# A change to a kernel

A Trainium2 kernel in raw Bass for eight cores. Each change is traced through the code before it is run; then its result is given, and at the end why.

## The inputs

The reference program's inputs, by name, type and shape, before any split over the cores:

~~~text
x: float32 [32, 56, 128]
ctx_768: float32 [32, 1500, 96]
g_xattn: float32 [1]
g_ffn: float32 [1]
L0_xattn_Wq: float32 [128, 128]
L0_xattn_bq: float32 [128]
L0_xattn_Wk: float32 [96, 128]
L0_xattn_bk: float32 [128]
L0_xattn_Wv: float32 [96, 128]
L0_xattn_bv: float32 [128]
L0_xattn_Wo: float32 [128, 128]
L0_xattn_bo: float32 [128]
L0_ffn_Wg: float32 [128, 8]
L0_ffn_bg: float32 [8]
L0_ffn_W1: float32 [8, 128, 512]
L0_ffn_b1: float32 [8, 512]
L0_ffn_W2: float32 [8, 512, 128]
L0_ffn_b2: float32 [8, 128]
~~~

## The kernel

This version passes the check below. Parts that the changes do not touch are left out, as marked.

~~~python
from contextlib import ExitStack
import numpy as np
import concourse.bass as bass
from concourse import mybir
F32 = mybir.dt.float32
F32R = mybir.dt.float32r
ALU = mybir.AluOpType
ACT = mybir.ActivationFunctionType
AX_X = mybir.AxisListType.X
NCORES = 8
P = 128
BATCHES, NQ, D = 32, 56, 128
NK, KD = 1500, 96
HEADS = 16
NE, HID = 8, 512
B = BATCHES // NCORES
TILES = 2
TP = B * NQ // TILES
TOK = B * NQ
HD = D // HEADS
QUADS = 4
QH = HEADS // QUADS
QR = QH * HD
SL = HID // P
NU = NE * SL
KEY_COLS = {"wk": D, "ident": P}
QUERY_COLS = {"wq": D, "bq": 1, "head_mask": HEADS, "quad_mask": QH, "wv": D}
LATER_COLS = {"gate_in": 2, "bo": D, "wo": D, "wg": NE, "bg": NE, "b1": NU, "b2": D, "lower": NE * NE}
def columns(table):
    at, found = 0, {}
    for name, width in table.items():
        found[name] = (at, at + width)
        at += width
    return found, at
KEY_AT, KEY_W = columns(KEY_COLS)
QUERY_AT, QUERY_W = columns(QUERY_COLS)
LATER_AT, LATER_W = columns(LATER_COLS)
def gated_xattn_moe(nc, x, ctxT_in, key_in, query_in, later_in, W1, W2, out):
    CR = KD + 1
    SCALE = float(HD) ** -0.5
    LN_EPS, GATE_EPS = 1e-5, 1e-12
    EULER = float(np.e)
    KT = 12
    KP = NK // KT
    GT = 4
    NG = KT // GT
    CK = GT * KP
    HQ = HEADS * NQ
    HALF = HQ // 2
    QN = QH * NQ
    SR = 3 * QR
    KS = SR + 1
    MT = HQ // P
    MN = MT * NG
    MH = -(-HALF // P)
    PAIRS = HEADS // 2
    PQ = 2 * NQ
    VW = 32
    VC = 2 * HD + 1
    J, R = 4, 2
    TOP = 2
    SLOTS = 5
    STEPS = 2 * KT
    GROUP = 6
    LAG = 2 * SLOTS
    SB, MB = 3, 3
    EARLY = 7
    SECOND_MAX = [(m, m + 1, g) for g in range(NG) for m in range(MH, MT)]
    MAX_JOBS = [[(m, m + 2, g) for g in range(NG) for m in range(0, MH, 2)] + SECOND_MAX]
    MAX_JOBS += [[(m, m + 1, g) for g in range(NG) for m in range(MH)] + SECOND_MAX] * (B - 1)
    FRONT = [("max", 0, 0), ("query", 1), ("max", 0, 1), ("key", 0, 2), ("max", 0, 2), ("value", 0, 0),
             ("max", 0, 3), ("select",), ("max", 0, 4), ("value", 0, 1), ("max", 0, 5), ("value", 0, 2),
             ("key", 1, 0), ("row", 0, 0), ("key", 1, 1)]
    KEYS_BY_ACT = 2
    FRONT_BANKS = {("key", 0, 0): "pv", ("key", 0, 1): "second", ("key", 0, 2): "pv", ("value", 0, 1): "pv",
                   ("key", 1, 0): "first", ("key", 1, 1): "pv"}
    WARM, WARM_COLS = 6, 208
    WORK = [
        ("m", "mv", "mm", "mvm", "", "m", "mk", "mmm", "wr", "cm", "", "mmv", "m", "cm", "mckm", "m", "wmm",
         "k", "m", "mm", "wr", "mm", "m", "k"),
        ("", "mm", "mwm", "", "mvmm", "", "", "mv", "mc", "c", "mmwrm", "mm", "", "kmc", "", "m", "wm", "m",
         "km", "mm", "", "rmw", "", "k"),
        ("m", "mm", "vmw", "mv", "m", "mm", "r", "wa", "m", "", "d", "mm", "pm", "wm", "", "v", "mm", "", "v",
         "", "wy", "rm", "", "m"),
        ("tm", "ml", "", "w", "mm", "", "m", "mw", "g", "gg", "hr", "h", "g", "w", "g", "h", "", "h", "", "h",
         "", "s", "whb", "h")]
    GW = SL * TP
    GATE_STEPS = 16
    FIRST_PAIRS = len(MAX_JOBS[0]) - len(SECOND_MAX)
    assert KT * KP == NK and MT * P == HQ and TILES * TP == TOK and TP == 2 * NQ
    with ExitStack() as stack:
        def sb(name, shape, dt=F32):
            return stack.enter_context(nc.sbuf_tensor(name, shape, dt))
        def psum(name, shape):
            return stack.enter_context(nc.psum_tensor(name, shape, F32))
        def sem(name):
            return stack.enter_context(nc.semaphore(name))
        work_ps = psum("work_ps", [P, SB + MB, 512])
        scores_ps, max_ps = work_ps[:, 0:SB], work_ps[:, SB:SB + MB]
        pv_ps = psum("pv_ps", [P, 512])
        misc_ps = psum("misc_ps", [P, 512])
        key_w = sb("key_w", [P, KEY_W])
        query_w = sb("query_w", [P, QUERY_W])
        later = sb("later", [P, LATER_W])
        def part_of(packed, table, name):
            return packed[:, table[name][0]:table[name][1]]
        wk_rows, ident = part_of(key_w, KEY_AT, "wk")[0:CR], part_of(key_w, KEY_AT, "ident")
        wq, bq_c, head_mask, quad_mask, wv = (part_of(query_w, QUERY_AT, n) for n in QUERY_COLS)
        wv_rows = wv[0:CR]
        gate_in, bo_b, wo, wg, bg_b, b1_cols, b2_rows, lower = (
# ... lines 111 to 123 left out
        q_full = sb("q_full", [P, TOK])
        q_round = sb("q_round", [P, TOK], F32R)
# ... lines 126 to 139 left out
        select = key_l[1][:].rearrange("p t k -> p (t k)")[:, 0:5 * QUADS * QR].rearrange(
            "p (g k r) -> p g k r", g=QUADS, k=5)
# ... lines 142 to 149 left out
        prob = [prob_all[0:KP, k] for k in range(SLOTS)]
        warm = prob_all[:, 0, 0:512]
        acc = sb("acc", [P, R, 2, TP])
        den_inv = sb("den_inv", [TP, HEADS])
        heads = sb("heads", [TP, D])
        headsT = sb("headsT", [P, TP])
        x_bo = sb("x_bo", [TP, TILES, D])
        x1 = sb("x1", [TP, TILES, D])
        xn2 = sb("xn2", [TP, D])
        x2T = sb("x2T", [P, TOK])
        w1 = sb("w1", [P, NE, HID])
        w2 = sb("w2", [P, NE, HID])
        gelu = [ctx_gelu[:].rearrange("p (e q) -> p e q", e=NE),
                val_gelu[:].rearrange("p (e q) -> p e q", e=NE)]
        gatesT = sb("gatesT", [P, TOK])
        x_out = sb("x_out", [TP, TILES, D])
        logit = sb("logit", [TP, NE])
        lexp = sb("lexp", [TP, NE])
        gates_all = sb("gates_all", [TP, TILES, P])
        rank = sb("rank", [TP, NE])
        lmax = sb("lmax", [TP, 1])
        lsum = sb("lsum", [TP, 1])
        cmp_gt = sb("cmp_gt", [TP, NE, NE])
        cmp_eq = sb("cmp_eq", [TP, NE, NE])
        table_warm = sb("table_warm", [P, 1])
        x_loaded = sem("x_loaded")
        key_w_loaded = sem("key_w_loaded")
        query_w_loaded = sem("query_w_loaded")
        later_loaded = sem("later_loaded")
        ctx_loaded = [sem(f"ctx_loaded{k}") for k in range(2)]
        ctx_part = [sem(f"ctx_part{g}") for g in range(NG)]
        ctx_ones_loaded = sem("ctx_ones_loaded")
        w1_loaded = sem("w1_loaded")
        w2_loaded = sem("w2_loaded")
        k_copied = [[sem(f"k{k}_half{n}_copied") for n in range(2)] for k in range(2)]
        k_part_copied = [sem(f"k_part{g}_copied") for g in range(NG)]
        out_stored = sem("out_stored")
        consts_ready = sem("consts_ready")
        first_ones_ready = sem("first_ones_ready")
        ones_copied = sem("ones_copied")
        val_ones_ready = sem("val_ones_ready")
# ... lines 191 to 200 left out
        ln_rstd = [sem(f"ln{n}_rstd") for n in (1, 2)]
        ln_done = [sem(f"ln{n}_done") for n in (1, 2)]
        xn_transposed = sem("xn_transposed")
        xnT_copied = sem("xnT_copied")
        q_projected = sem("q_projected")
        q_copied = [sem(f"q_tile{t}_copied") for t in range(TILES)]
        q_selected = sem("q_selected")
        q_mix_copied = sem("q_mix_copied")
        q_rounded = sem("q_rounded")
# ... lines 210 to 212 left out
        q_quad_ready = sem("q_quad_ready")
# ... lines 214 to 217 left out
        k_projected = sem("k_projected")
        first_h_ready = sem("first_h_ready")
# ... lines 220 to 256 left out
        def units_of(b):
            return STEPS * (b + 1)
        kinds = {
            "m": [("max", b, i) for b in range(B) for i in range(len(MAX_JOBS[b]))][FIRST_PAIRS:],
            "r": [("row", b, n) for b in range(B) for n in range(2)][1:],
            "k": [("key", b, g) for b in range(B) for g in range(NG)][NG + 2:],
            "v": [("value", b, g) for b in range(B) for g in range(NG)][NG:],
            "w": [("weigh", k) for k in range(len(units) // GROUP - 1)],
            "h": [("hidden", e) for e in range(EARLY)],
            "c": [("round", b, g) for b in range(2, B) for g in range(NG)],
            "g": [("gate", i) for i in range(3, GATE_STEPS, 3)],
            "a": [("acc",)], "d": [("heads",)], "p": [("project",)], "y": [("apply",)], "t": [("tokens",)],
            "l": [("logits",)], "s": [("gates",)], "b": [("biases",)]}
        taken = {letter: iter(jobs) for letter, jobs in kinds.items()}
        steps = {(b, step): [next(taken[letter]) for letter in WORK[b][step]]
                 for b in range(B) for step in range(STEPS)}
        def jobs_after(u):
            return steps[units[u][0], u % STEPS]
        order = [("key", 0, 0), ("key", 0, 1)] + FRONT
        for u in range(len(units)):
            order += jobs_after(u)
        max_order = [job[1:] for job in order if job[0] == "max"]
        assert all(order.count(job) == 1 for jobs in kinds.values() for job in jobs)
        late = list(range(EARLY, NE))
        def rows_of(b):
            return 2 * (b + 1)
        def read_of(job):
            if job[0] == "key":
                return k_full_ready, NG * job[1] + job[2] + 1
            if job[0] == "value":
                return val_copied, NG * job[1] + job[2] + 1
            if job[0] == "row":
                return rows_placed, 2 * job[1] + job[2] + 1
            return {"acc": (heads_ready, 1), "heads": (headsT_copied, 1), "project": (x1_ready, 1),
                    "tokens": (x2T_ready, 1), "logits": (gate_step, 1), "gates": (gates_copied, 1),
                    "biases": (biases_added, 1)}[job[0]]
        def max_size(b, i):
            return MAX_JOBS[b][i][1] - MAX_JOBS[b][i][0]
        def maxes_before(b):
            return sum(len(jobs) for jobs in MAX_JOBS[:b])
# ... lines 297 to 299 left out
        for job, k in max_at.items():
            if max_size(*job) == 2:
                max_slot[job] = SB - 1 + 2 * (k % 2)
            else:
                max_slot[job] = SB + singles % MB
                singles += 1
            used = range(max_slot[job], max_slot[job] + max_size(*job))
# ... lines 307 to 311 left out
        for job in order:
# ... lines 313 to 316 left out
        def bank_of(job):
            return {"misc": misc_ps, "pv": pv_ps, "first": scores_ps[:, 0], "second": scores_ps[:, 1]}[FRONT_BANKS.get(job, "misc")]
        def x_bank(t):
            return misc_ps[:, t * TP:(t + 1) * TP]
        def query_bank(t):
            return scores_ps[:, 0, 0:TP] if t == 0 else misc_ps[:, TOK:TOK + TP]
        def max_banks(b, i):
            return work_ps[:, max_slot[b, i]:max_slot[b, i] + max_size(b, i), 0:CK]
        def keys_copied(b, n):
            return k_copied[b % 2][n], 16 * 3 * (QUADS // 2) * (b // 2 + (n == 1 or b % 2 == 1))
        def prob_of(u):
            return prob[u // 2 % SLOTS][:, u % 2 * HALF:(u % 2 + 1) * HALF]
        def second_bank(k):
            return work_ps[0:TP, (2, 5, 3, 4)[k] if k < 4 else 5 - k % 2, 0:D]
        def hidden_bank(t, e):
            return max_ps[:, e % MB] if t == 0 else work_ps[:, e % 4]
        block = stack.enter_context(nc.Block())
        @block.sync
        def _(sp):
            def load_ctx(b):
                if b == 3:
                    sp.wait_ge(k_projected, NG * 2)
                    sp.wait_ge(val_done, NG * 2)
                sp.dma_start(ctxT[b % 2][0:KD], ctxT_in[b][0:KD].rearrange("c (t p) -> c t p", p=KP)
                             ).then_inc(ctx_loaded[b % 2], 16)
            def load_ctx_ones(k):
                sp.dma_start(ctxT[k][KD:CR], ctxT_in[k][KD:CR].rearrange("c (t p) -> c t p", p=KP)
                             ).then_inc(ctx_ones_loaded, 16)
            def copy_key_rows(b, g, tiles, copied):
                for n, part in enumerate((key_h[b % 2], key_l[b % 2], key_h[b % 2])):
                    sp.dma_start(keys[n * QR:(n + 1) * QR, b % 2, g, tiles].bitcast(F32),
                                 part[g * QR:(g + 1) * QR, tiles].bitcast(F32)).then_inc(copied, 16)
            def copy_keys(b):
                sp.wait_ge(k_l_ready, NG * (b + 1))
                for g in range(QUADS):
                    if b >= 2 and g % 2 == 0:
                        sp.wait_ge(scored, STEPS * (b - 2) + KT * (g // 2 + 1))
                    copy_key_rows(b, g, slice(0, KT), k_copied[b % 2][g // 2])
            def load_weights(src, dst, quarter, loaded):
                experts = slice(2 * quarter, 2 * quarter + 2)
                sp.dma_start(dst[:, experts], src[:, experts]).then_inc(loaded, 16)
            sp.dma_start(x_nat[:], x).then_inc(x_loaded, 16)
            for g in range(NG):
                sp.dma_start(ctxT[0][0:KD, GT * g:GT * g + GT],
                             ctxT_in[0][0:KD, g * CK:(g + 1) * CK].rearrange("c (t p) -> c t p", p=KP)
                             ).then_inc(ctx_part[g], 16)
                if g == 0:
                    for k in range(2):
                        load_ctx_ones(k)
            sp.dma_start(later[:], later_in).then_inc(later_loaded, 16)
            load_ctx(1)
            sp.wait_ge(first_ones_ready, 2)
            for k, first in ((0, 2), (1, 0), (1, 2)):
                sp.dma_start(keys[SR:KS, k, first:first + 2].bitcast(F32), keys[SR:KS, 0, 0:2].bitcast(F32)
                             ).then_inc(ones_copied, 16)
            for g in range(NG):
                sp.wait_ge(k_l_ready, g + 1)
                for quad in range(QUADS // 2):
                    copy_key_rows(0, quad, slice(GT * g, GT * g + GT), k_part_copied[g])
            for quad in range(QUADS // 2, QUADS):
                copy_key_rows(0, quad, slice(0, KT), k_copied[0][1])
            copy_keys(1)
            load_ctx(3)
            copy_keys(2)
            for n in range(4):
                load_weights(W1, w1, n, w1_loaded)
            copy_keys(3)
            for n in range(4):
                load_weights(W2, w2, n, w2_loaded)
            for t in range(TILES):
                sp.wait_ge(summed, NE * (t + 1))
                sp.dma_start(out[:, t], x_out[:, t]).then_inc(out_stored, 16)
            sp.wait_ge(out_stored, 16 * TILES)
        @block.gpsimd
        def _(pool):
            def root(n, t):
                pool.wait_ge(ln_eps[n], t + 1)
                nc.gpsimd.tensor_tensor(out=rstd[n][:, t:t + 1], in0=var_eps[n][:, t:t + 1], in1=minus_half[:, t:t + 1],
                                        op=ALU.pow).then_inc(ln_rstd[n], 1)
            def spread_heads(b, n):
                tokens = slice(b * NQ, (b + 1) * NQ)
                heads8 = slice(n * HEADS // 2, (n + 1) * HEADS // 2)
                if b >= 2:
                    pool.wait_ge(max_reduced, maxes_before(b - 1))
                nc.gpsimd.tensor_tensor(
                    out=q_h[b % 2][:, heads8, :],
                    in0=q_full[:, tokens].rearrange("p (a q) -> p a q", a=1).to_broadcast([P, HEADS // 2, NQ]),
                    in1=head_mask[:, heads8].rearrange("p (h a) -> p h a", a=1).to_broadcast([P, HEADS // 2, NQ]),
                    op=ALU.mult).then_inc(q_h_ready, 1)
            def spread_quads(b):
                tokens = slice(b * NQ, (b + 1) * NQ)
                if b >= 2:
                    pool.wait_ge(scored, units_of(b - 2))
                else:
                    pool.wait_ge(q_mix_copied, QUADS // 2)
                for g in range(QUADS):
                    last = nc.gpsimd.tensor_tensor(
                        out=q_quad[b % 2][0:3 * QR, g].rearrange("p (h q) -> p h q", q=NQ),
                        in0=q_mix[:, g:g + 1, tokens].to_broadcast([3 * QR, QH, NQ]),
                        in1=quad_mask[0:3 * QR].rearrange("p (h a) -> p h a", a=1).to_broadcast([3 * QR, QH, NQ]),
                        op=ALU.mult)
                last.then_inc(q_quad_ready, 1)
            def gate_exponentials(t):
                pool.wait_ge(gate_step, GATE_STEPS * t + 3)
                nc.gpsimd.tensor_tensor(out=lexp[:], in0=euler[:], in1=logit[:], op=ALU.pow).then_inc(gate_exp, 1)
            def value_ones(k):
                nc.gpsimd.memset(val[k][:, :, :, HD * 2:VC], 1.0).then_inc(val_ones_ready, 1)
            def split_high(b, g):
                i = NG * b + g
                pool.wait_ge(k_full_ready, i + 1)
                if b >= 2 and g == 0:
                    for n in range(b == 2, 2):
                        pool.wait_ge(*keys_copied(b - 2, n))
                    for part_copied in k_part_copied:
                        pool.wait_ge(part_copied, 16 * 3 * QUADS // 2)
                    pool.wait_ge(max_reduced, maxes_before(b - 1))
                nc.gpsimd.tensor_tensor(out=key_h[b % 2][:, GT * g:GT * g + GT].rearrange("c t p -> c (t p)"),
                                        in0=key_full[:, i % NG], in1=zero[:].to_broadcast([P, CK]), op=ALU.add
                                        ).then_inc(k_h_ready, 1)
            def split_low(b, g):
                i = NG * b + g
                tiles = slice(GT * g, GT * g + GT)
                if b < KEYS_BY_ACT:
                    pool.wait_ge(first_h_ready, i + 1)
                    pool.wait_ge(k_full_ready, i + 1)
                else:
                    pool.wait_ge(k_h_ready, i - NG * KEYS_BY_ACT + 1)
                nc.gpsimd.tensor_tensor(out=key_l[b % 2][:, tiles].rearrange("c t p -> c (t p)"),
                                        in0=key_full[:, i % NG],
                                        in1=key_h[b % 2][:, tiles].rearrange("c t p -> c (t p)").bitcast(F32),
                                        op=ALU.subtract).then_inc(k_l_ready, 1)
            def ctx_low(b, g):
                i = NG * (b - 2) + g
                pool.wait_ge(ctx_h_ready, i + 1)
                if i >= 2:
                    pool.wait_ge(k_projected, 2 * NG + i - 1)
                nc.gpsimd.tensor_tensor(out=ctx_l[:, i % 2],
                                        in0=ctxT[b % 2][:, GT * g:GT * g + GT].rearrange("c t p -> c (t p)"),
                                        in1=ctx_h[:, i % 2].bitcast(F32), op=ALU.subtract).then_inc(ctx_l_ready, 1)
            nc.gpsimd.memset(warm, 0.0).then_inc(warm_ready, 1)
            nc.gpsimd.memset(minus_half[:], -0.5).then_inc(consts_ready, 1)
            nc.gpsimd.memset(euler[:], EULER).then_inc(consts_ready, 1)
            nc.gpsimd.memset(zero[:], 0.0).then_inc(consts_ready, 1)
            nc.gpsimd.memset(gates_all[:], 0.0).then_inc(consts_ready, 1)
            nc.gpsimd.memset(select.bitcast(F32), 0.0).then_inc(select_zeros_ready, 1)
            nc.gpsimd.memset(neg_max[:].bitcast(F32), 0.0).then_inc(neg_zeros_ready, 1)
            pool.wait_ge(consts_ready, 4)
            for t in range(TILES):
                root(0, t)
            pool.wait_ge(query_w_loaded, 16)
            value_ones(0)
            value_ones(1)
            pool.wait_ge(q_copied[0], 1)
            spread_heads(0, 1)
            split_low(0, 0)
            split_low(0, 1)
            pool.wait_ge(q_rounded, 1)
            nc.gpsimd.tensor_tensor(out=q_low[:], in0=q_full[:], in1=q_round[:].bitcast(F32), op=ALU.subtract
                                    ).then_inc(q_split, 1)
            split_low(0, 2)
            spread_quads(0)
            spread_heads(1, 0)
            for g in range(NG):
                split_low(1, g)
            nc.gpsimd.tensor_tensor(out=wk_h[:], in0=wk_rows, in1=zero[0:CR].to_broadcast([CR, D]), op=ALU.add
                                    ).then_inc(wk_h_ready, 1)
            pool.wait_ge(wk_h_ready, 1)
            nc.gpsimd.tensor_tensor(out=wk_l[:], in0=wk_rows, in1=wk_h[:].bitcast(F32), op=ALU.subtract
                                    ).then_inc(wk_l_ready, 1)
            spread_heads(1, 1)
            ctx_low(2, 0)
            spread_quads(1)
            ctx_low(2, 1)
            for n in range(2):
                spread_heads(2, n)
            split_high(2, 0)
            split_low(2, 0)
            ctx_low(2, 2)
            for g in range(1, NG):
                split_high(2, g)
                split_low(2, g)
            spread_quads(2)
            ctx_low(3, 0)
            ctx_low(3, 1)
            for n in range(2):
                spread_heads(3, n)
            split_high(3, 0)
            split_low(3, 0)
            ctx_low(3, 2)
            for g in range(1, NG):
                split_high(3, g)
                split_low(3, g)
            pool.wait_ge(bo_ready, 1)
            nc.gpsimd.tensor_tensor(out=x_bo[:], in0=x_nat[:],
                                    in1=bo_gated[:].rearrange("p (a d) -> p a d", a=1).to_broadcast([TP, TILES, D]),
                                    op=ALU.add).then_inc(x_bo_ready, 1)
            spread_quads(3)
            for t in range(TILES):
                root(1, t)
                gate_exponentials(t)
        @block.scalar
        def _(act):
            act.dma_start(key_w[:], key_in).then_inc(key_w_loaded, 16)
            act.dma_start(query_w[:], query_in).then_inc(query_w_loaded, 16)
            def key_job(b, g):
                i = NG * b + g
                bank = bank_of(("key", b, g))
                act.wait_ge(k_projected, i + 1)
                if b < KEYS_BY_ACT:
                    nc.scalar.activation(key_h[b][:, GT * g:GT * g + GT],
                                         bank[:, 0:CK].rearrange("c (t p) -> c t p", p=KP),
                                         ACT.Copy).then_inc(first_h_ready, 1)
                    if i == 0:
                        copy_xnT(1)
                if b >= 1:
                    act.wait_ge(k_l_ready, i - NG + 1)
                nc.scalar.activation(key_full[:, i % NG], bank[:, 0:CK], ACT.Copy).then_inc(k_full_ready, 1)
            def copy_xnT(t):
                act.wait_ge(xn_transposed, t + 1)
                nc.scalar.activation(xnT[:, t * TP:(t + 1) * TP], x_bank(t), ACT.Copy
                                     ).then_inc(xnT_copied, 1)
            def row_job(b, n):
                first, end = ((0, MH), (MH, MT))[n]
                act.wait_ge(max_transposed, 2 * b + n + 1)
                if b >= 2:
                    act.wait_ge(scored, units_of(b - 2))
                nc.scalar.activation(q_quad[b % 2][SR:KS].rearrange("p g n -> p (g n)")[:, first * P:end * P],
                                     misc_ps[0:KS - SR, 0:(end - first) * P], ACT.Copy).then_inc(rows_placed, 1)
            def round_ctx(b, g):
                i = NG * (b - 2) + g
                act.wait_ge(ctx_loaded[b % 2], 16 * ((b + 1) // 2))
                if i >= 2:
                    act.wait_ge(k_projected, 2 * NG + i - 1)
                nc.scalar.activation(ctx_h[:, i % 2], ctxT[b % 2][:, GT * g:GT * g + GT].rearrange("c t p -> c (t p)"),
                                     ACT.Copy).then_inc(ctx_h_ready, 1)
            def value_job(b, g):
                act.wait_ge(val_done, NG * b + g + 1)
                nc.scalar.activation(val[b % 2][:, GT * g:GT * g + GT, :, 0:2 * HD],
                                     bank_of(("value", b, g))[0:KP].rearrange("k (t p d) -> k t p d", t=GT, d=2 * HD),
                                     ACT.Copy).then_inc(val_copied, 1)
            def finish_acc(b):
                act.wait_ge(pv_done, units_of(b))
                if b == 2:
                    act.wait_ge(acc_transposed, 1)
                half = slice((b % 2) * NQ, (b % 2 + 1) * NQ)
                nc.scalar.activation(acc[:].rearrange("p r a q -> p (r a) q")[:, :, half],
                                     pv_ps[:, 0:R * PQ].rearrange("p (n q) -> p n q", q=NQ),
                                     ACT.Copy).then_inc(acc_copied, 1)
            def do(job):
                if job[0] == "key":
                    key_job(*job[1:])
                elif job[0] == "value":
                    value_job(*job[1:])
                elif job[0] == "row" and job[1] >= 1:
                    row_job(*job[1:])
                elif job[0] == "round":
                    round_ctx(*job[1:])
                elif job[0] == "weigh" and GROUP * (job[1] + 1) % STEPS == 0:
                    finish_acc(GROUP * (job[1] + 1) // STEPS - 1)
            act.wait_ge(key_w_loaded, 16)
            act.wait_ge(select_zeros_ready, 1)
            ident_quads = ident.rearrange("p (g a r) -> p g a r", g=QUADS, a=1)
            nc.scalar.activation(select[:, :, 0:2], ident_quads.to_broadcast([P, QUADS, 2, QR]), ACT.Copy)
            nc.scalar.activation(select[:, :, 4:5], ident_quads, ACT.Copy).then_inc(select_ready, 1)
            nc.scalar.activation(ident_r[:], ident, ACT.Copy).then_inc(ident_ready, 1)
            copy_xnT(0)
            key_job(0, 0)
            key_job(0, 1)
            act.wait_ge(q_projected, 2)
            nc.scalar.activation(q_full[:, TP:TOK], query_bank(1), ACT.Identity, bias=bq_c
                                 ).then_inc(q_copied[1], 1)
            for t in range(TILES):
                act.wait_ge(q_copied[t], 1)
            nc.scalar.activation(q_round[:], q_full[:], ACT.Copy).then_inc(q_rounded, 1)
            for job in FRONT:
                if job == ("select",):
                    act.wait_ge(q_selected, 1)
                    for a in range(QUADS // 2):
                        nc.scalar.activation(q_mix[:, 2 * a:2 * a + 2],
                                             scores_ps[0:SR, a, 0:2 * TOK].rearrange("p (g q) -> p g q", g=2),
                                             ACT.Copy).then_inc(q_mix_copied, 1)
                do(job)
                if job == ("value", 0, NG - 1):
                    act.wait_ge(k_projected, NG)
                    act.dma_start(ctxT[0][0:KD], ctxT_in[2][0:KD].rearrange("c (t p) -> c t p", p=KP)
                                  ).then_inc(ctx_loaded[0], 16)
            for u, (b, t, n) in enumerate(units):
                step = u % STEPS
                act.wait_ge(scored, u + 1)
                if u >= LAG:
                    act.wait_ge(pv_done, u - LAG + 1)
                nc.scalar.activation(prob_of(u), scores_ps[0:KP, u % SB, 0:HALF], ACT.Exp, scale=SCALE
                                     ).then_inc(exp_done, 1)
                if u == 1:
                    act.wait_ge(later_loaded, 16)
                    nc.scalar.activation(gate_tanh[:], gate_in, ACT.Tanh).then_inc(tanh_ready, 1)
                for job in jobs_after(u):
                    do(job)
            nc.scalar.activation(table_warm[:], gate_tanh[:, 0:1], ACT.Gelu)
            def gelu_pair(n):
                act.wait_ge(hidden_kept, 2 * n + 2)
                nc.scalar.activation(gelu[0][:, 2 * n:2 * n + 2], gelu[0][:, 2 * n:2 * n + 2], ACT.Gelu
                                     ).then_inc(gelu_done, 1)
            def gelu_second(e):
                if e % 2:
                    act.wait_ge(hidden_kept, NE + e // 2 + 1)
                    nc.scalar.activation(gelu[1][:, e], gelu[1][:, e], ACT.Gelu).then_inc(gelu_done, 1)
                else:
                    act.wait_ge(hidden_done, NE + e + 1)
                    for sl in range(SL):
                        units = slice(sl * TP, (sl + 1) * TP)
# ... lines 628 to 635 left out
        def _(dve):
# ... lines 637 to 643 left out
            def norm_apply(n, t, dst, src):
                dve.wait_ge(ln_rstd[n], t + 1)
                nc.vector.tensor_scalar(dst, src, mean_var[n][:, t, 0:1], rstd[n][:, t:t + 1],
                                        ALU.subtract, ALU.mult).then_inc(ln_done[n], 1)
            def max_job(b, i):
                m0, m1, g = MAX_JOBS[b][i]
# ... lines 650 to 665 left out
            def place_row(n):
                first, end = ((0, MH), (MH, MT))[n]
                dve.wait_ge(max_transposed, n + 1)
                nc.vector.tensor_copy(q_quad[0][SR:KS].rearrange("p g n -> p (g n)")[:, first * P:end * P],
                                      misc_ps[0:KS - SR, 0:(end - first) * P]).then_inc(rows_placed, 1)
            def finish_acc():
                dve.wait_ge(pv_done, len(units))
                half = slice((B - 1) % 2 * NQ, ((B - 1) % 2 + 1) * NQ)
                nc.vector.tensor_copy(acc[:].rearrange("p r a q -> p (r a) q")[:, :, half],
                                      pv_ps[:, 0:R * PQ].rearrange("p (n q) -> p n q", q=NQ)).then_inc(acc_copied, 1)
            def denominators(t):
                dve.wait_ge(acc_transposed, t + 1)
                nc.vector.reciprocal(den_inv[:].rearrange("q (n a) -> q n a", a=1),
                                     misc_ps[0:TP, :].rearrange("q (n w) -> q n w", w=VW)[:, :, 2 * HD:2 * HD + 1]
                                     ).then_inc(den_ready, 1)
# ... lines 681 to 690 left out
            def copy_headsT(t):
                dve.wait_ge(heads_transposed, t + 1)
                nc.vector.tensor_copy(headsT[:], misc_ps[:, 0:TP]).then_inc(headsT_copied, 1)
# ... lines 694 to 700 left out
            def copy_tokens(t):
                dve.wait_ge(x2_transposed, t + 1)
                nc.vector.tensor_copy(x2T[:, t * TP:(t + 1) * TP], misc_ps[:, 0:TP]).then_inc(x2T_ready, 1)
# ... lines 704 to 750 left out
            def copy_gates(t):
                dve.wait_ge(gates_transposed, t + 1)
                nc.vector.tensor_copy(gatesT[:, t * TP:(t + 1) * TP], misc_ps[:, 0:TP]).then_inc(gates_copied, 1)
            def add_biases(t):
                dve.wait_ge(biases_done, t + 1)
                nc.vector.tensor_tensor(x_out[:, t], misc_ps[0:TP, 0:D], x1[:, t], ALU.add).then_inc(biases_added, 1)
# ... lines 757 to 773 left out
            def scale_bias():
                dve.wait_ge(tanh_ready, 1)
                nc.vector.tensor_scalar(bo_gated[:], bo_b[0:TP], gate_tanh[0:TP, 0:1], None, ALU.mult
                                        ).then_inc(bo_ready, 1)
            def do(job):
                if job[0] == "max":
                    max_job(*job[1:])
                elif job[0] == "row" and job[1] == 0:
                    place_row(job[2])
                elif job[0] == "hidden":
                    keep_hidden(0, job[1])
                elif job[0] == "acc":
                    denominators(0)
                    normalise(0)
                elif job[0] == "heads":
                    copy_headsT(0)
                elif job[0] == "project":
                    residual(0)
                elif job[0] == "apply":
                    norm_apply(1, 0, xn2[:], x1[:, 0])
                elif job[0] == "tokens":
                    copy_tokens(0)
                elif job[0] == "logits":
                    for i in range(3):
                        gate(0, i)
                elif job[0] == "gate":
                    for i in range(job[1], min(GATE_STEPS, job[1] + 3)):
                        gate(0, i)
                elif job[0] == "gates":
                    copy_gates(0)
                elif job[0] == "biases":
                    add_biases(0)
# ... lines 806 to 810 left out
            for t in range(TILES):
                norm_apply(0, t, xn[:, t], x_nat[:, t])
            dve.wait_ge(q_projected, 1)
            nc.vector.tensor_scalar(q_full[:, 0:TP], query_bank(0), bq_c, None, ALU.add
                                    ).then_inc(q_copied[0], 1)
            dve.wait_ge(q_copied[0], 1)
            heads8 = slice(0, HEADS // 2)
            nc.vector.tensor_tensor(
# ... lines 819 to 861 left out
        def _(pe):
            mm = nc.tensor.matmul
            def claim(job):
                if bank_wait[job] is not None:
                    pe.wait_ge(*bank_wait[job])
                return bank_of(job)
            def key_job(b, g):
                bank = claim(("key", b, g))
                if b == 0:
                    pe.wait_ge(ctx_part[g], 16)
                    if g == 0:
                        pe.wait_ge(ctx_ones_loaded, 32)
                elif b == 1 and g == 0:
                    pe.wait_ge(ctx_loaded[1], 16)
                if b < 2:
                    mm(bank[:, 0:CK], wk_rows, ctxT[b % 2][:, GT * g:GT * g + GT], start=True, stop=True
                       ).then_inc(k_projected, 1)
                else:
                    i = NG * (b - 2) + g
                    pe.wait_ge(wk_l_ready, 1)
                    pe.wait_ge(ctx_h_ready, i + 1)
                    mm(bank[:, 0:CK], wk_h[:], ctx_h[:, i % 2], start=True, stop=False)
                    mm(bank[:, 0:CK], wk_l[:], ctx_h[:, i % 2], start=False, stop=False)
                    pe.wait_ge(ctx_l_ready, i + 1)
                    mm(bank[:, 0:CK], wk_h[:], ctx_l[:, i % 2], start=False, stop=True).then_inc(k_projected, 1)
            def max_job(b, i):
                m0, m1, g = MAX_JOBS[b][i]
# ... lines 889 to 903 left out
                for m in range(m0, m1):
                    last = mm(banks[:, m - m0], q_h[b % 2][:].rearrange("p h q -> p (h q)")[:, m * P:(m + 1) * P],
                              key_h[b % 2][:, GT * g:GT * g + GT], start=True, stop=True)
                last.then_inc(max_scored, 1)
            def row_job(b, n):
                bank = claim(("row", b, n))
                pe.wait_ge(neg_max_ready, 2 * b + n + 1)
                if b == n == 0:
                    pe.wait_ge(ident_ready, 1)
                first, end = ((0, MH), (MH, MT))[n]
                for m in range(first, end):
                    last = mm(bank[:, (m - first) * P:(m - first + 1) * P], neg_max[:, m], ident_r[:],
                              start=True, stop=True)
                last.then_inc(max_transposed, 1)
            def value_job(b, g):
                bank = claim(("value", b, g))
                if (b, g) == (0, 0):
                    pe.wait_ge(query_w_loaded, 16)
                if b >= 2 and g == 0:
                    pe.wait_ge(ctx_loaded[b % 2], 16 * ((b + 1) // 2))
                for t in range(GT):
                    last = mm(bank[0:KP, t * D:(t + 1) * D], ctxT[b % 2][:, GT * g + t], wv_rows,
                              start=True, stop=True)
                last.then_inc(val_done, 1)
            def select_quads():
                pe.wait_ge(select_ready, 1)
                pe.wait_ge(q_split, 1)
                pe.wait_ge(*read_of(("key", 0, 1)))
                for g in range(QUADS):
                    place = scores_ps[0:SR, g // 2, (g % 2) * TOK:(g % 2 + 1) * TOK]
                    mm(place, select[:, g, 0:3].rearrange("p k r -> p (k r)"), q_round[:],
                       start=True, stop=False)
                    last = mm(place, select[:, g, 2:5].rearrange("p k r -> p (k r)"), q_low[:],
                              start=False, stop=True)
                last.then_inc(q_selected, 1)
            def score_unit(u):
                b, t, n = units[u]
                if b == 0 and n == 0 and t % GT == 0:
                    pe.wait_ge(k_part_copied[t // GT], 16 * 3 * QUADS // 2)
                if t == 0:
                    if b or n:
                        pe.wait_ge(*keys_copied(b, n))
                    if n == 0:
                        pe.wait_ge(q_quad_ready, b + 1)
                    if u == 0:
                        pe.wait_ge(first_ones_ready, 2)
                        pe.wait_ge(*read_of(("key", 1, 0)))
                    else:
                        pe.wait_ge(ones_copied, 16 * 3)
                    pe.wait_ge(rows_placed, 2 * b + n + 1)
                if u >= SB:
                    pe.wait_ge(exp_done, u - SB + 1)
                for g in (2 * n, 2 * n + 1):
                    last = mm(scores_ps[0:KP, u % SB, (g % 2) * QN:(g % 2 + 1) * QN], keys[0:KS, b % 2, g, t],
                              q_quad[b % 2][0:KS, g], start=True, stop=True)
                last.then_inc(scored, 1)
            def value_unit(u):
                b, t, r = units[u]
                pe.wait_ge(exp_done, u + 1)
                if t == 0 and r == 0:
                    pe.wait_ge(val_copied, NG * (b + 1))
                    if b == 0:
                        pe.wait_ge(*read_of(("key", 1, 1)))
                    pe.wait_ge(val_ones_ready, min(b + 1, 2))
                    if b >= 1:
                        pe.wait_ge(acc_copied, b)
                for j in range(J):
                    last = mm(pv_ps[VW * j:VW * j + VC, r * PQ:(r + 1) * PQ], val[b % 2][:, t, J * r + j, :],
                              prob_of(u)[:, j * PQ:(j + 1) * PQ], start=(t == 0 and r == 0), stop=(t == KT - 1),
                              skip_group_check=True)
                last.then_inc(pv_done, 1)
            def transpose_acc(t):
                pe.wait_ge(acc_copied, 2 * t + 2)
# ... lines 977 to 980 left out
                for n in range(2 * R):
                    last = nc.tensor.transpose(misc_ps[0:TP, n * P:(n + 1) * P], acc[:, n // 2, n % 2], ident)
                last.then_inc(acc_transposed, 1)
            def transpose_heads(t):
                pe.wait_ge(heads_ready, t + 1)
                if t == 0:
                    claim(("heads",))
                nc.tensor.transpose(misc_ps[:, 0:TP], heads[:], ident[0:TP, 0:TP]).then_inc(heads_transposed, 1)
            def project(t):
                pe.wait_ge(headsT_copied, t + 1)
                if t == 0:
                    claim(("project",))
                mm(misc_ps[0:TP, 0:D], headsT[:], wo, start=True, stop=True).then_inc(projected, 1)
            def transpose_tokens(t):
                pe.wait_ge(ln_done[1], t + 1)
                if t == 0:
                    claim(("tokens",))
                nc.tensor.transpose(misc_ps[:, 0:TP], xn2[:], ident[0:TP, 0:TP]).then_inc(x2_transposed, 1)
            def make_logits(t):
                pe.wait_ge(x2T_ready, t + 1)
                if t == 0:
                    claim(("logits",))
                mm(misc_ps[0:TP, 0:NE], x2T[:, t * TP:(t + 1) * TP], wg, start=True, stop=True).then_inc(logits_done, 1)
            def transpose_gates(t):
                pe.wait_ge(gate_step, GATE_STEPS * (t + 1))
                if t == 0:
                    claim(("gates",))
                nc.tensor.transpose(misc_ps[:, 0:TP], gates_all[:, t], ident[0:TP, 0:TP]
                                    ).then_inc(gates_transposed, 1)
            def weigh_biases(t):
                pe.wait_ge(gates_copied, t + 1)
                if t == 0:
                    claim(("biases",))
                mm(misc_ps[0:TP, 0:D], gatesT[:, t * TP:(t + 1) * TP], b2_rows, start=True, stop=True
                   ).then_inc(biases_done, 1)
            def hidden(t, e):
                if t == 0:
                    if e == 0:
                        pe.wait_ge(w1_loaded, 16 * 4)
                    if e < MB:
                        pe.wait_ge(max_reduced, maxes_before(B))
                    else:
                        pe.wait_ge(hidden_kept, e - MB + 1)
                else:
                    if e >= 4 and e % 2:
# ... lines 1026 to 1031 left out
                for sl in range(SL):
                    last = mm(bank[:, sl * TP:(sl + 1) * TP], w1[:, e, sl * P:(sl + 1) * P],
                              x2T[:, t * TP:(t + 1) * TP], start=True, stop=True)
                last.then_inc(hidden_done, 1)
            def second(k):
                t, e = k // NE, k % NE
                pe.wait_ge(gelu_done, e // 2 + 1 if t == 0 else NE // 2 + e + 1)
                if k == 0:
                    pe.wait_ge(w2_loaded, 16 * 4)
                if 1 <= k < 4:
                    pe.wait_ge(hidden_kept, NE - 3 + k)
                elif k >= 4:
                    pe.wait_ge(summed, 2 if k == 4 else k - 1)
                for sl in range(SL):
                    last = mm(second_bank(k), gelu[t][:, e, sl * TP:(sl + 1) * TP],
                              w2[:, e, sl * D:(sl + 1) * D], start=(sl == 0), stop=(sl == SL - 1))
                last.then_inc(multiplied, 1)
            def keep_warm():
                mm(pv_ps[:, 0:WARM_COLS], warm[:, 0:P], warm[:, 0:WARM_COLS], start=True, stop=True)
            def transpose_x(t):
                pe.wait_ge(ln_done[0], t + 1)
                if t:
                    pe.wait_ge(xnT_copied, t)
                nc.tensor.transpose(x_bank(t), xn[:, t], ident[0:TP, 0:TP]).then_inc(xn_transposed, 1)
            def project_queries(t):
                pe.wait_ge(xnT_copied, t + 1)
                if t == 0:
                    pe.wait_ge(query_w_loaded, 16)
                mm(query_bank(t), wq, xnT[:, t * TP:(t + 1) * TP], start=True, stop=True
                   ).then_inc(q_projected, 1)
            pe.wait_ge(warm_ready, 1)
            for i in range(WARM):
                keep_warm()
            pe.wait_ge(key_w_loaded, 16)
            transpose_x(0)
            keep_warm()
            project_queries(0)
            key_job(0, 0)
            transpose_x(1)
            key_job(0, 1)
            def do(job):
                if job[0] == "key":
                    key_job(*job[1:])
                elif job[0] == "value":
                    value_job(*job[1:])
                elif job[0] == "max":
                    max_job(*job[1:])
                elif job[0] == "row":
                    row_job(*job[1:])
                elif job[0] == "weigh":
                    for v in range(GROUP * job[1], GROUP * (job[1] + 1)):
                        value_unit(v)
                elif job[0] == "hidden":
                    hidden(0, job[1])
                elif job[0] == "query":
                    project_queries(1)
                elif job[0] == "select":
                    select_quads()
                elif job[0] == "acc":
                    transpose_acc(0)
                elif job[0] == "heads":
                    transpose_heads(0)
                elif job[0] == "project":
                    project(0)
                elif job[0] == "tokens":
                    transpose_tokens(0)
                elif job[0] == "logits":
                    make_logits(0)
                elif job[0] == "gates":
                    transpose_gates(0)
                elif job[0] == "biases":
                    weigh_biases(0)
# ... lines 1104 to 1135 left out
def _packed(table, width, parts):
    a = np.zeros((P, width), np.float32)
    for name, v in parts.items():
        a[0:v.shape[0], table[name][0]:table[name][1]] = v
    return a
def kernel(x, ctx_768, g_xattn, g_ffn, L0_xattn_Wq, L0_xattn_bq, L0_xattn_Wk, L0_xattn_bk, L0_xattn_Wv, L0_xattn_bv,
# ... lines 1142 to 1144 left out
    def rows(v):
        return np.broadcast_to(np.asarray(v).reshape(1, -1), (P, np.asarray(v).size))
# ... lines 1147 to 1151 left out
    query_in = _packed(QUERY_AT, QUERY_W, {
        "head_mask": (part[:, None] // HD == np.arange(HEADS)[None]).astype(np.float32),
        "quad_mask": (part[:, None] // HD % QH == np.arange(QH)[None]).astype(np.float32),
        "wq": Wq, "bq": bq[:, None],
        "wv": np.concatenate([np.asarray(L0_xattn_Wv), np.asarray(L0_xattn_bv)[None]], axis=0)})
# ... lines 1157 to 1169 left out
    args = [nc.dram_tensor(f"{n}_dram", a.shape, F32, kind="ExternalInput").ap() for n, a in in_maps[0].items()]
    out = nc.dram_tensor("out_dram", (TP, TILES, D), F32, kind="ExternalOutput").ap()
# ... lines 1172 to 1177 left out
~~~

## The check

Each version is built for the chip and then run in the instruction-level simulator with its race detector on. The run must end, and the outputs must be finite and agree with the reference within bounds. A version can fail by a data race, a semaphore race, a deadlock, NaN or inf, wrong values, a read of memory that it has not written, or a refusal by the build. The simulator fills memory that was never written with NaN and refuses most reads of bytes that still belong to an earlier tile.

## Change 1, to the kernel above

~~~diff
--- before.py
+++ after.py
@@ -68,13 +68,13 @@
     SECOND_MAX = [(m, m + 1, g) for g in range(NG) for m in range(MH, MT)]
     MAX_JOBS = [[(m, m + 2, g) for g in range(NG) for m in range(0, MH, 2)] + SECOND_MAX]
     MAX_JOBS += [[(m, m + 1, g) for g in range(NG) for m in range(MH)] + SECOND_MAX] * (B - 1)
-    FRONT = [("max", 0, 0), ("query", 1), ("max", 0, 1), ("key", 0, 2), ("max", 0, 2), ("value", 0, 0),
-             ("max", 0, 3), ("select",), ("max", 0, 4), ("value", 0, 1), ("max", 0, 5), ("value", 0, 2),
+    FRONT = [("value", 0, 0), ("max", 0, 0), ("key", 0, 1), ("max", 0, 1), ("query", 1), ("max", 0, 2), ("key", 0, 2),
+             ("max", 0, 3), ("value", 0, 1), ("max", 0, 4), ("select",), ("max", 0, 5), ("value", 0, 2),
              ("key", 1, 0), ("row", 0, 0), ("key", 1, 1)]
     KEYS_BY_ACT = 2
-    FRONT_BANKS = {("key", 0, 0): "pv", ("key", 0, 1): "second", ("key", 0, 2): "pv", ("value", 0, 1): "pv",
-                   ("key", 1, 0): "first", ("key", 1, 1): "pv"}
-    WARM, WARM_COLS = 6, 208
+    FRONT_BANKS = {("key", 0, 0): "pv", ("value", 0, 0): "second", ("key", 0, 1): "pv", ("key", 0, 2): "second",
+                   ("value", 0, 1): "pv", ("key", 1, 0): "first", ("key", 1, 1): "pv"}
+    WARM, WARM_COLS = 6, 192
     WORK = [
         ("m", "mv", "mm", "mvm", "", "m", "mk", "mmm", "wr", "cm", "", "mmv", "m", "cm", "mckm", "m", "wmm",
          "k", "m", "mm", "wr", "mm", "m", "k"),
@@ -175,6 +175,7 @@
         x_loaded = sem("x_loaded")
         key_w_loaded = sem("key_w_loaded")
         query_w_loaded = sem("query_w_loaded")
+        wv_loaded = sem("wv_loaded")
         later_loaded = sem("later_loaded")
         ctx_loaded = [sem(f"ctx_loaded{k}") for k in range(2)]
         ctx_part = [sem(f"ctx_part{g}") for g in range(NG)]
@@ -272,7 +273,7 @@
                  for b in range(B) for step in range(STEPS)}
         def jobs_after(u):
             return steps[units[u][0], u % STEPS]
-        order = [("key", 0, 0), ("key", 0, 1)] + FRONT
+        order = [("key", 0, 0)] + FRONT
         for u in range(len(units)):
             order += jobs_after(u)
         max_order = [job[1:] for job in order if job[0] == "max"]
@@ -410,12 +411,13 @@
                 else:
                     pool.wait_ge(q_mix_copied, QUADS // 2)
                 for g in range(QUADS):
-                    last = nc.gpsimd.tensor_tensor(
+                    half = nc.gpsimd.tensor_tensor(
                         out=q_quad[b % 2][0:3 * QR, g].rearrange("p (h q) -> p h q", q=NQ),
                         in0=q_mix[:, g:g + 1, tokens].to_broadcast([3 * QR, QH, NQ]),
                         in1=quad_mask[0:3 * QR].rearrange("p (h a) -> p h a", a=1).to_broadcast([3 * QR, QH, NQ]),
                         op=ALU.mult)
-                last.then_inc(q_quad_ready, 1)
+                    if g % 2:
+                        half.then_inc(q_quad_ready, 1)
             def gate_exponentials(t):
                 pool.wait_ge(gate_step, GATE_STEPS * t + 3)
                 nc.gpsimd.tensor_tensor(out=lexp[:], in0=euler[:], in1=logit[:], op=ALU.pow).then_inc(gate_exp, 1)
@@ -461,11 +463,10 @@
             nc.gpsimd.memset(select.bitcast(F32), 0.0).then_inc(select_zeros_ready, 1)
             nc.gpsimd.memset(neg_max[:].bitcast(F32), 0.0).then_inc(neg_zeros_ready, 1)
             pool.wait_ge(consts_ready, 4)
-            for t in range(TILES):
-                root(0, t)
+            root(0, 0)
+            pool.wait_ge(ln_done[0], 1)
+            root(0, 1)
             pool.wait_ge(query_w_loaded, 16)
-            value_ones(0)
-            value_ones(1)
             pool.wait_ge(q_copied[0], 1)
             spread_heads(0, 1)
             split_low(0, 0)
@@ -474,16 +475,19 @@
             nc.gpsimd.tensor_tensor(out=q_low[:], in0=q_full[:], in1=q_round[:].bitcast(F32), op=ALU.subtract
                                     ).then_inc(q_split, 1)
             split_low(0, 2)
+            value_ones(0)
+            value_ones(1)
             spread_quads(0)
             spread_heads(1, 0)
-            for g in range(NG):
+            for g in range(2):
                 split_low(1, g)
+            spread_heads(1, 1)
+            split_low(1, 2)
             nc.gpsimd.tensor_tensor(out=wk_h[:], in0=wk_rows, in1=zero[0:CR].to_broadcast([CR, D]), op=ALU.add
                                     ).then_inc(wk_h_ready, 1)
             pool.wait_ge(wk_h_ready, 1)
             nc.gpsimd.tensor_tensor(out=wk_l[:], in0=wk_rows, in1=wk_h[:].bitcast(F32), op=ALU.subtract
                                     ).then_inc(wk_l_ready, 1)
-            spread_heads(1, 1)
             ctx_low(2, 0)
             spread_quads(1)
             ctx_low(2, 1)
@@ -517,7 +521,9 @@
         @block.scalar
         def _(act):
             act.dma_start(key_w[:], key_in).then_inc(key_w_loaded, 16)
-            act.dma_start(query_w[:], query_in).then_inc(query_w_loaded, 16)
+            first, end = QUERY_AT["wv"]
+            act.dma_start(query_w[:, 0:first], query_in[:, 0:first]).then_inc(query_w_loaded, 16)
+            act.dma_start(query_w[:, first:end], query_in[:, first:end]).then_inc(wv_loaded, 16)
             def key_job(b, g):
                 i = NG * b + g
                 bank = bank_of(("key", b, g))
@@ -581,14 +587,14 @@
             nc.scalar.activation(ident_r[:], ident, ACT.Copy).then_inc(ident_ready, 1)
             copy_xnT(0)
             key_job(0, 0)
-            key_job(0, 1)
-            act.wait_ge(q_projected, 2)
-            nc.scalar.activation(q_full[:, TP:TOK], query_bank(1), ACT.Identity, bias=bq_c
-                                 ).then_inc(q_copied[1], 1)
-            for t in range(TILES):
-                act.wait_ge(q_copied[t], 1)
-            nc.scalar.activation(q_round[:], q_full[:], ACT.Copy).then_inc(q_rounded, 1)
             for job in FRONT:
+                if job == ("query", 1):
+                    act.wait_ge(q_projected, 2)
+                    nc.scalar.activation(q_full[:, TP:TOK], query_bank(1), ACT.Identity, bias=bq_c
+                                         ).then_inc(q_copied[1], 1)
+                    for t in range(TILES):
+                        act.wait_ge(q_copied[t], 1)
+                    nc.scalar.activation(q_round[:], q_full[:], ACT.Copy).then_inc(q_rounded, 1)
                 if job == ("select",):
                     act.wait_ge(q_selected, 1)
                     for a in range(QUADS // 2):
@@ -918,7 +924,7 @@
             def value_job(b, g):
                 bank = claim(("value", b, g))
                 if (b, g) == (0, 0):
-                    pe.wait_ge(query_w_loaded, 16)
+                    pe.wait_ge(wv_loaded, 16)
                 if b >= 2 and g == 0:
                     pe.wait_ge(ctx_loaded[b % 2], 16 * ((b + 1) // 2))
                 for t in range(GT):
@@ -928,7 +934,7 @@
             def select_quads():
                 pe.wait_ge(select_ready, 1)
                 pe.wait_ge(q_split, 1)
-                pe.wait_ge(*read_of(("key", 0, 1)))
+                pe.wait_ge(*read_of(("key", 0, 2)))
                 for g in range(QUADS):
                     place = scores_ps[0:SR, g // 2, (g % 2) * TOK:(g % 2 + 1) * TOK]
                     mm(place, select[:, g, 0:3].rearrange("p k r -> p (k r)"), q_round[:],
@@ -943,8 +949,7 @@
                 if t == 0:
                     if b or n:
                         pe.wait_ge(*keys_copied(b, n))
-                    if n == 0:
-                        pe.wait_ge(q_quad_ready, b + 1)
+                    pe.wait_ge(q_quad_ready, 2 * b + n + 1)
                     if u == 0:
                         pe.wait_ge(first_ones_ready, 2)
                         pe.wait_ge(*read_of(("key", 1, 0)))
@@ -1063,12 +1068,11 @@
             for i in range(WARM):
                 keep_warm()
             pe.wait_ge(key_w_loaded, 16)
+            key_job(0, 0)
             transpose_x(0)
             keep_warm()
             project_queries(0)
-            key_job(0, 0)
             transpose_x(1)
-            key_job(0, 1)
             def do(job):
                 if job[0] == "key":
                     key_job(*job[1:])
~~~

### Trace

1. The diff, hunk by hunk.
 - FRONT is reordered: value (0,0) is first, key (0,1) moves in, and select comes after max (0,4).
 - FRONT_BANKS: key (0,0) stays "pv", value (0,0) becomes "second", key (0,1) "pv", key (0,2) "second". WARM_COLS goes from 208 to 192.
 - New semaphore wv_loaded.
 - `order` now begins with key (0,0) alone.
 - spread_quads increments q_quad_ready at g=1 and g=3.
 - Pool prologue: root(0,1) follows a wait on ln_done[0]; value_ones moves later; spread_heads(1,1) moves before split_low(1,2).
 - ACT: query_w arrives by two DMAs.
 - ACT: the q_full copy and q_round move inside the FRONT loop.
 - PE value_job waits for wv_loaded; select_quads waits for key (0,2).
 - score_unit waits for q_quad_ready at 2b+n+1.
 - PE prologue: key_job(0,0) moves before transpose_x(0), keep_warm and project_queries(0); key_job(0,1) leaves it.

2. Split load. QUERY_COLS lists wv last, so `query_w[:, 0:first]` holds wq, bq, head_mask and quad_mask, and the second DMA holds wv. PE project_queries(0) and Pool wait for query_w_loaded at 16. The printed reader of wv_rows is value_job, whose first call waits for wv_loaded at 16. The two DMAs have separate semaphores, so neither can satisfy the other's wait. Closed.

3. q_quad_ready. Batch 0 takes it to 1 after quads 0,1 and to 2 after 2,3; batch 1 to 3 and 4; batch 3 ends at 8. score_unit at t=0 waits for 1 for (b,n)=(0,0), 2 for (0,1), 4 for (1,1) and 8 for (3,1). It reads quads 2n and 2n+1. Does an increment at g=1 cover g=0? One Pool engine issues both, and each Q7 core is FIFO over its own 16 partitions. The Trainium skill's "GPSIMD Engine Reference" says an instruction completes when all eight cores are done, and each core has finished g=0 before its share of g=1, so the increment at g=1 covers g=0. Closed.

4. Pool order. Can root(0,1) deadlock? ln_done[0] reaches 1 by DVE norm_apply(0,0), which waits for ln_rstd[0] at 1, given by root(0,0). ln_eps comes from norm_stats, left out; the printed DVE loop runs norm_apply(0) before norm_apply(1), so this wait needs nothing later. value_ones writes val columns at and beyond 2*HD while ACT writes 0:2*HD; value_unit waits for val_ones_ready at 1 or 2. spread_heads(1,1) makes the third Pool increment of q_h_ready, still after (1,0). split_low(1,2) still precedes the wk work. No cycle appears.

5. Do the PSUM claims in FRONT hold?
 - value (0,0) takes scores bank 1, fresh.
 - key (0,1) takes pv after key (0,0), so its claim concerns ACT's read of key (0,0).
 - key (0,2) takes bank 1 after value (0,0).
 - value (0,1) takes pv after key (0,1).
 - The two-bank max jobs take work banks 2,3 and 4,5 by turns.
 The bank_wait construction is partly left out, so its exact entries are not claimed. select_quads writes banks 0 and 1. Bank 1's last reader is key (0,2), covered by `pe.wait_ge(*read_of(("key", 0, 2)))`, k_full_ready at 3. Bank 0 held query_bank(0), read by DVE before q_copied[0]; q_split follows q_rounded, which follows both q_copied waits.

6. value (0,2) falls to misc. Its previous users are x_bank(0), x_bank(1) and query_bank(1), columns 0:336. PE passed q_split in select_quads before value (0,2), and q_split follows q_copied[1] and both xnT copies. No stale reader remains.

7. ACT order in FRONT. ACT drains value (0,0), key (0,1), then at ("query",1) waits for q_projected at 2. PE reaches project_queries(1) after max (0,0), key (0,1) and max (0,1). project_queries(1) needs xnT_copied at 2, from copy_xnT(1) inside ACT's key_job(0,0), before ACT enters FRONT. PE's transpose_x(1) precedes FRONT and needs xnT_copied at 1. The max jobs need spread_heads(0,1), which waits only for q_copied[0], on DVE. No ring is found in the printed lines.

8. PE prologue. The new issue order is six keep_warm, wait key_w_loaded, key_job(0,0), transpose_x(0), keep_warm, project_queries(0), transpose_x(1). key (0,0) maps to "pv", so `mm(bank[:, 0:CK], wk_rows, ...)` writes pv_ps[:, 0:500] (CK = 4*125) and increments k_projected to 1. What does the seventh warm matmul write? `mm(pv_ps[:, 0:WARM_COLS], warm[:, 0:P], warm[:, 0:WARM_COLS], start=True, stop=True)` writes pv_ps[:, 0:192], the same bank, over 192 of the 500 key columns. warm was set to 0.0, so those columns become zeros.

9. Does a wait keep that write behind the reader? keep_warm holds no wait. transpose_x(0) before it waits for ln_done[0] at 1 only, since its `if t:` wait is skipped. ACT reads the bank in key_job(0,0), first into key_h[0], then into key_full. Its waits on PE before the first read are copy_xnT(0)'s xn_transposed at 1 and k_projected at 1. Both are met by instructions issued before keep_warm, which increments nothing. PE's next wait on ACT, xnT_copied at 1 in project_queries(0), comes after keep_warm and reports copy_xnT(0), not the key read.

10. Could the schedule hide it? ACT cannot start the key read before transpose_x(0) completes and copy_xnT(0) is issued, while keep_warm directly follows that transpose on PE. The likely timing puts zeros in the columns before ACT reads, with an overlap also possible. The second read, after copy_xnT(1), is equally unguarded against this keep_warm: PE's transpose_x(1) and its increment do come after keep_warm in PE order, and matmuls complete in order by the skill's "TensorE: Matmul & The Clock Gate", so that read is ordered but finds zeros. The first read into key_h stays unordered with the warm write. In the old order key_job(0,0) came after this keep_warm and overwrote its columns.

11. Ranking. The unordered PE write and ACT read of pv_ps[:, 0:192] exist on every schedule and meet the race detector early. Wrong keys for the first 192 context rows are the later consequence of the same placement. The other changes close on their printed waits. The forecast is a data race in the pv bank between the seventh keep_warm and ACT's copy of key (0,0) into key_h.

Verdict before the run: it fails with a data race (chance of passing: 4 in 100).

### Result

The version failed with a data race.

~~~text
PsumBankConflict: PSUM bank conflict (core 0): Activation READ(pv_ps) and the earlier PE WRITE(pv_ps) both use PSUM bank 6, partitions 0-31, and nothing orders them: the earlier instruction is PE instruction #9 and engine Activation is only synchronized with PE instructions through #8.
Prior Instruction I-1147 :  PE Matmult out=[dt.float32@pv_ps_set:[[512, 128], [1, 192]]] in=[dt.float32@prob_all_set:[[4480, 128], [1, 192]], dt.float32@prob_all_set:[[4480, 128], [1, 128]]] start_tensor_calc=True stop_tensor_calc=True tile_size=(128, 128) tile_position=(0, 0) 
Current Instruction I-297 : ACT Activation wait:S[k_projected]>=1 out=[dt.float32r@key_h0_set:[[1500, 128], [1, 500]]] in=[dt.float32@pv_ps_set:[[512, 128], [1, 500]], 0, 1, 0] func=ActivationFunctionType.Copy  update:S[first_h_ready]++1
~~~

## Trying a fix

Steps 8 and 9 found this fault. PE instruction #9, Matmult I-1147 with 192 columns, is the seventh `keep_warm()`; I-297 is ACT's first read in `key_job(0, 0)`, whose `k_projected` wait synchronizes it only through #8. Placing that warm matmul before the key matmul gives it the order it had.

~~~diff
--- before.py
+++ after.py
@@ -1069,7 +1069,7 @@
                 keep_warm()
             pe.wait_ge(key_w_loaded, 16)
+            keep_warm()
             key_job(0, 0)
             transpose_x(0)
-            keep_warm()
             project_queries(0)
             transpose_x(1)
~~~

All seven warm writes to pv_ps now precede the key matmul, whose k_projected increment orders ACT behind them, and the key matmul overwrites their zeros. No count or wait changes, and every part of the reorder stays. The remaining risk is a fault hidden behind the early stop, likely in the left-out bank_wait entries for the reordered FRONT jobs. The printed claims and waits show none. Chance of passing: 85 in 100.

The patched version passed the check.

The pass confirms the cure, though the patched version was not run on a chip. "whose `k_projected` wait synchronizes it only through #8" is false: that wait reaches #7, and ACT's earlier `xn_transposed` wait reaches #8. "every part of the reorder stays" is false too: the key matmul no longer precedes `keep_warm()`, and no filler stands between the transpose and `project_queries(0)`. "likely in the left-out bank_wait entries" guessed at left-out lines.

## Why change 1 failed

The rule is from the Trainium skill's page "PSUM — Partial Sum Buffer": two engines may not touch one bank and quadrant unordered. Before the change the key matmul followed the last printed warm write in PE order, and ACT waited for the key, which protected the bank and overwrote the zeros.

On a chip the keys would be wrong. The page says colliding reads return wrong data. Even without a collision, `warm` is zero, and ACT's later copy into `key_full` would find zeros in 192 columns. Not run on a chip.

The trace in hindsight. The forecast of the trace was right. Steps 8 to 10 decided it: bank, columns, missing wait and the ordered second read all recount correctly.

Step 10 is false in "equally unguarded": `xn_transposed` at 2 orders the second read behind this `keep_warm()`, as the same sentence goes on to say.

Step 7 is false in "which waits only for q_copied[0]": before `spread_heads(0, 1)` the Pool queue also waits for `consts_ready` at 4, `ln_eps[0]` at 1 and 2, `ln_done[0]` at 1 and `query_w_loaded` at 16. These need nothing from the max jobs in the printed lines.

Step 4 rested on the left-out `norm_stats`, step 5 on the left-out `bank_wait` construction, and step 7 on the left-out `max_job`. The patched version keeps those parts and passed, so in the simulator their doubts are settled.

To carry over. When a patch moves a matmul ahead of filler matmuls that write a fixed PSUM bank, check whether the moved result lives in that bank and whether its reader's waits cover the filler, which here signals nothing. A wait that covers the filler removes only the race: where the filler writes the result's columns before they are read, the reader still finds the filler's values.
